# A change to a kernel

A Trainium2 kernel in Tile for eight cores. Each change is traced through the code before it is run; then its result is given, and at the end why.

## The inputs

From the reference program:

~~~python
kernel_name = 'mk_conv_preact_d2_conv_nchw192_r2_4ca40f'
~~~

The reference program's inputs, by name, type and shape, before any split over the cores:

~~~text
x: bfloat16 [4, 96, 128, 128]
L0_conv_ln_w: bfloat16 [96]
L0_conv_ln_b: bfloat16 [96]
L0_conv_q_w: bfloat16 [96, 96]
L0_conv_q_dw: bfloat16 [96, 1, 3, 3]
L0_conv_kv_w: bfloat16 [48, 96]
L0_conv_kv_dw: bfloat16 [48, 1, 3, 3]
L0_conv_proj_w: bfloat16 [96, 96]
L0_conv_temperature: bfloat16 [8, 1, 1]
L1_conv_w1: bfloat16 [96, 96, 1, 1]
L1_conv_w3: bfloat16 [96, 96, 3, 3]
L1_conv_w5: bfloat16 [96, 96, 5, 5]
L1_conv_wd: bfloat16 [96, 96, 3, 3]
L1_conv_wf: bfloat16 [96, 384, 1, 1]
~~~

## The kernel

This version passes the check below.

~~~python
import numpy as np
import concourse.bass as bass
import concourse.tile as tile
from concourse import mybir
from concourse.libnrt import (
    PhysicalAddress,
    get_dma_mask_from_physical,
    logical_to_physical_core_id,
)
from contextlib import ExitStack
BF = mybir.dt.bfloat16
F32 = mybir.dt.float32
ALU = mybir.AluOpType
AF = mybir.ActivationFunctionType
AX = mybir.AxisListType
ENG = mybir.EngineType
PSUM = bass.MemoryType.PSUM
C = 96
W = 128
HR = 64
GROUPS = [list(range(8))]
PROD = ((2, ((10, 5),)), (3, ((2, 6), (6, 7))), (0, ((0, 0), (11, 3))), (1, ((4, 2), (8, 4))))
NW = 8
UNITS = [(r, 8) for r in range(0, 56, 8)] + [(56, 4), (60, 4)]
ZW = 250
def input_shard_spec():
    return {"x": (("core_a", "core_b"), None, None, None)}
def _consts():
    import ml_dtypes
    bf = ml_dtypes.bfloat16
    gm = np.zeros((128, 2, 128), np.float32)
    for j in range(2):
        for p in range(128):
            c = (p if p < 96 else p - 32) if j == 0 else p % 64
            gm[c // 3 * 3 : c // 3 * 3 + 3, j, p] = 1.0 / (3 * 16384)
    gm = gm.reshape(128, 256)
    cen = np.zeros((128, 96), np.float32)
    cen[:96] = np.eye(96) - 1.0 / 96
    kid = np.zeros((128, 24), np.float32)
    kid[96:120] = np.eye(24)
    neg = np.zeros((128, 24), np.float32)
    neg[:48, 12:] = -1e30
    neg[48:96, :12] = -1e30
    rowm = np.zeros((128, 4), np.float32)
    for p in range(128):
        rowm[p, p // 32] = 1.0
    f32c = np.concatenate([gm, cen, kid, neg, rowm], axis=1)
    ident = np.eye(128, dtype=np.float32).astype(bf)
    selb = np.zeros((8, 1024 + 96), np.float32)
    for r in range(8):
        selb[r, r * 128 : r * 128 + 96] = 1.0
        selb[r, 1024 + r * 12 : 1024 + r * 12 + 12] = 1.0
    mask = np.zeros((8, 128, 2), np.float32)
    ones = np.zeros((8, 70, 130), np.float32)
    for r in range(8):
        mask[r, :, 0] = r % 2
        mask[r, :, 1] = 1 - r % 2
        ones[r, :, 1:129] = 1.0
        if r % 2 == 0:
            ones[r, :3] = 0.0
        else:
            ones[r, 67:] = 0.0
    return f32c, ident, selb.astype(bf), mask, ones.astype(bf)
def kernel(tc, ins, outs):
    nc = tc.nc
    V, S, T, P = nc.vector, nc.scalar, nc.tensor, nc.gpsimd
    x, out = ins["x"], outs[0]
    f32c_np, ident_np, selb_np, mask_np, ones_np = _consts()
    f32c_d = nc.inline_tensor(f32c_np, name="f32c")
    ident_d = nc.inline_tensor(ident_np, name="identc")
    selb_d = nc.inline_tensor(selb_np, name="selbc")
    mask_d = nc.inline_tensor(mask_np, name="maskc")
    ones_d = nc.inline_tensor(ones_np, name="onesc")
    pid = nc.sync.partition_id()
    half = pid % 2
    with ExitStack() as es:
        per = es.enter_context(tc.sbuf_pool(name="per", bufs=1))
        f32c = per.tile([128, 404], F32, name="f32c_t")
        ident = per.tile([128, 128], BF, name="ident")
        maskt = per.tile([128, 2], F32, name="mask_t")
        XA = per.tile([C, 68, 132], BF, name="XA")
        Wc = per.tile([128, 4, NW, C], BF, name="Wc")
        g2 = per.tile([128, 2, 2], F32, name="g2")
        nm2 = per.tile([C, 1], F32, name="nm2")
        eps5 = per.tile([128, 1], F32, name="eps5")
        Wp = per.tile([C, 2, NW, C], BF, name="Wp")
        MT = per.tile([128, 4, 128], BF, name="MT")
        VC = per.tile([128, 17, W], BF, name="VC")
        X = per.tile([C, 70, W], BF, name="X")
        gm = f32c[0:96, 0:256]
        cen = f32c[0:96, 256:352]
        kid = f32c[:, 352:376]
        negm = f32c[0:96, 376:400]
        rowm = f32c[:, 400:404]
        ps = es.enter_context(tc.tile_pool(name="ps", bufs=1, space=PSUM))
        def pa(name):
            return ps.tile([128, 2, 512], F32, name=name, tag="pa", bufs=2)
        def pb(name):
            return ps.tile([128, 512], F32, name=name, tag="pb", bufs=2)
        def pc(name):
            return ps.tile([128, 512], F32, name=name, tag="pc", bufs=1)
        acc = ps.tile([128, 512], F32, name="acc", tag="acc", bufs=1)
        ee = ExitStack()
        bufs = {}
        ea = ee.enter_context(tc.sbuf_pool(name="early", bufs=1))
        XR = ea.tile([128, 35, 2, 130], BF, name="XR")
        for tag, shape, n in (("TT", [128, 4, 4, 130], 3), ("g", [C, 8, W], 2), ("sq", [C, 8, W], 2)):
            for i in range(n):
                bufs[tag, i] = ea.tile(shape, BF, name=f"{tag}b{i}")
        VP = ea.tile([128, 68, 32], BF, name="VP")
        Z = ea.tile([128, HR, ZW], BF, name="Z")
        selb = ea.tile([8, 1120], BF, name="selb")
        sel = selb[:, 0:1024].rearrange("r (y c) -> r y c", y=8)
        sel8 = selb[:, 1024:1120]
        onesb = ea.tile([128, 1], BF, name="onesb")
        onesf = ea.tile([128, 96], F32, name="onesf")
        qw = ea.tile([C, C], BF, name="qw")
        kw = ea.tile([24, C], BF, name="kw")
        vw = ea.tile([24, C], BF, name="vw")
        dwb = ea.tile([97, 144, 9], BF, name="dwb")
        lnc = ea.tile([C, 2], BF, name="lnc")
        pw = ea.tile([C, C], BF, name="pw")
        tmp8 = ea.tile([8, 1], BF, name="tmp8")
        w1 = ea.tile([C, C], BF, name="w1")
        w3 = ea.tile([C, C, 9], BF, name="w3")
        w5 = ea.tile([C, C, 25], BF, name="w5")
        wd = ea.tile([C, C, 9], BF, name="wd")
        wf = ea.tile([C, 4 * C], BF, name="wf")
        dj = ea.tile([128, 4], F32, name="dj")
        V.memset(eps5[:], 1e-5)
        S.activation(dj[:, 0:1], eps5[:], AF.Sqrt)
        V.memset(onesb[:], 1.0)
        V.memset(XR[96:128], 0.0)
        V.memset(XR[0:96, :, :, 0:1], 0.0)
        V.memset(XR[0:96, :, :, 129:130], 0.0)
        xi = x[0]
        sp, aq = nc.sync, nc.scalar
        def flat2(ap):
            return ap.rearrange("c o a b -> (c o a b)")
        for k in range(4):
            sp.dma_start(out=X[:, 3 + 16 * k : 19 + 16 * k, :], in_=xi[:, bass.ds(half * 64 + 16 * k, 16), :])
        aq.dma_start(out=ident[:], in_=ident_d[:, :])
        aq.dma_start(out=qw[:], in_=ins["L0_conv_q_w"][:, :])
        aq.dma_start(out=kw[:], in_=ins["L0_conv_kv_w"][0:24, :])
        aq.dma_start(out=vw[:], in_=ins["L0_conv_kv_w"][24:48, :])
        aq.dma_start(out=lnc[:, 0:1], in_=ins["L0_conv_ln_w"][:].unsqueeze(1))
        aq.dma_start(out=lnc[:, 1:2], in_=ins["L0_conv_ln_b"][:].unsqueeze(1))
        aq.dma_start(out=f32c[:], in_=f32c_d[:, :])
        kvd = ins["L0_conv_kv_dw"]
        P.dma_start(out=dwb[:, 24:120, :].rearrange("p o t -> p (o t)"), in_=flat2(ins["L0_conv_q_dw"][:, :, :, :]).partition_broadcast(97))
        P.dma_start(out=dwb[:, 0:24, :].rearrange("p o t -> p (o t)"), in_=flat2(kvd[24:48, :, :, :]).partition_broadcast(97))
        P.dma_start(out=dwb[:, 120:144, :].rearrange("p o t -> p (o t)"), in_=flat2(kvd[0:24, :, :, :]).partition_broadcast(97))
        P.dma_start(out=selb[:], in_=selb_d[:, :])
        sp.dma_start(out=X[:, 0:3, :], in_=xi[:, bass.ds(half * 61, 3), :])
        sp.dma_start(out=X[:, 67:70, :], in_=xi[:, bass.ds(half * 61 + 64, 3), :])
        sp.dma_start(out=maskt[:], in_=mask_d[bass.ds(pid, 1), :, :].rearrange("o p m -> (o p) m"))
        sp.dma_start(
            out=XR[96:97].rearrange("p s t w -> p (s t w)"),
            in_=ones_d[bass.ds(pid, 1), :, :].rearrange("o h w -> o (h w)"),
        )
        sp.dma_start(out=wf[:], in_=ins["L1_conv_wf"][:, :, :, :].rearrange("o m a b -> o (m a b)"))
        sp.dma_start(out=w5[:], in_=ins["L1_conv_w5"][:, :, :, :].rearrange("o m a b -> o m (a b)"))
        sp.dma_start(out=w3[:], in_=ins["L1_conv_w3"][:, :, :, :].rearrange("o m a b -> o m (a b)"))
        sp.dma_start(out=wd[:], in_=ins["L1_conv_wd"][:, :, :, :].rearrange("o m a b -> o m (a b)"))
        sp.dma_start(out=w1[:], in_=ins["L1_conv_w1"][:, :, :, :].rearrange("o m a b -> o (m a b)"))
        sp.dma_start(out=pw[:], in_=ins["L0_conv_proj_w"][:, :])
        sp.dma_start(out=tmp8[:], in_=ins["L0_conv_temperature"][:, :, :].rearrange("h a b -> h (a b)"))
        def x_pixels(g):
            t = pa(f"xt{g}")
            for r in range(8):
                T.matmul(t[:, r // 4, (r % 4) * C : (r % 4 + 1) * C], lhsT=X[:, 3 + 8 * g + r, :], rhs=ident[0:C, 0:C], start=True, stop=True)
            S.copy(
                Z[:, 8 * g : 8 * g + 8, 0:C].rearrange("p (b r) c -> p b r c", b=2),
                t[:, :, 0 : 4 * C].rearrange("p b (r c) -> p b r c", r=4),
            )
        V.memset(Z[:, :, 96:97], 1.0)
        bst = ea.tile([C, 8, 6], F32, name="bst")
        for g in range(8):
            if g % 2 == 0:
                x_pixels(g)
                for r in range(8 * g, 8 * g + 8):
                    T.matmul(acc[0:96, 256:353], lhsT=Z[:, r, 0:C], rhs=Z[:, r, 0:97], start=(r == 0), stop=(r == 55))
            else:
                for q in range(2):
                    V.bn_stats(bst[:, g - 1 + q, :], X[:, 3 + 8 * g + 4 * q : 7 + 8 * g + 4 * q, :].rearrange("c h w -> c (h w)"))
        mv = ea.tile([C, 2], F32, name="mv")
        V.bn_aggr(mv[:], bst[:].rearrange("c k s -> c (k s)"))
        E1 = ea.tile([C, 2], F32, name="E1")
        R1 = ea.tile([C, 2], F32, name="R1")
        sx = ea.tile([C, 2], F32, name="sx")
        junk = ea.tile([128, 128], F32, name="junk")
        ex2 = ea.tile([C, 1], F32, name="ex2")
        own2 = ea.tile([C, 1], F32, name="own2")
        V.scalar_tensor_tensor(ex2[:], mv[:, 0:1], mv[:, 0:1], mv[:, 1:2], ALU.mult, ALU.add)
        V.scalar_tensor_tensor(junk[0:96, 0:96], acc[0:96, 256:352], 1.0, ident[0:96, 0:96], ALU.mult, ALU.mult, accum_out=own2[:])
        V.scalar_tensor_tensor(E1[:, 0:1], mv[:, 0:1], 4096.0, acc[0:96, 352:353], ALU.mult, ALU.add)
        V.scalar_tensor_tensor(E1[:, 1:2], ex2[:], 4096.0, own2[:], ALU.mult, ALU.add)
        def swap(dst, src, stream):
            with tc.collective(replica_groups=GROUPS, stream=stream, shared_outs=[dst], sems=1) as cc:
                for arm in tc.SwitchCoreId([ENG.Pool], n=128):
                    peer = logical_to_physical_core_id(arm.logical ^ 1)
                    pa_ = PhysicalAddress.from_phys(peer)
                    mask = get_dma_mask_from_physical(arm.pa.phys, peer)
                    cc.remote_dma(dst, src, remote_sem=cc.sems[0], pid=pa_.pnc, routing_id=pa_.rid, dma_engine_mask=mask)
                cc.wait_inc(cc.sems[0], 16, acquire=[dst])
        swap(R1[:], E1[:], "stats")
        V.tensor_tensor(sx[:], E1[:], R1[:], ALU.add)
        def group_norm(dst, sums, n, name):
            t = pb(name)
            for j in range(n):
                T.matmul(t[:, 2 * j : 2 * j + 2], lhsT=gm[:, j * 128 : (j + 1) * 128], rhs=sums, start=True, stop=True)
            tv = t[:, 0 : 2 * n].rearrange("p (j s) -> p j s", s=2)
            V.tensor_copy(dst[:, :, 0:1], tv[:, :, 0:1])
            nv = ea.tile([128, n, 1], F32, name=name + "v")
            nw = ea.tile([128, n, 1], F32, name=name + "w")
            V.tensor_tensor(nw[:], dst[:, :, 0:1], dst[:, :, 0:1], ALU.mult)
            V.tensor_tensor(nv[:], tv[:, :, 1:2], nw[:], ALU.subtract)
            V.tensor_scalar(nv[:], nv[:], 0.0, None, ALU.max)
            S.activation(nv[:], nv[:], AF.Sqrt, bias=eps5[:])
            V.reciprocal(dst[:, :, 1:2], nv[:])
        g1 = ea.tile([128, 1, 2], F32, name="g1")
        group_norm(g1, sx[:], 1, "gn1")
        b1 = ea.tile([C, 1], F32, name="b1")
        V.scalar_tensor_tensor(b1[:], g1[0:96, 0, 0:1], -1.0, g1[0:96, 0, 1:2], ALU.mult, ALU.mult)
        lnf = ea.tile([C, 2], F32, name="lnf")
        P.tensor_copy(lnf[:], lnc[:])
        L = ea.tile([C, 97], F32, name="L")
        P.tensor_scalar(L[:, 0:96], cen, lnf[:, 0:1], None, ALU.mult)
        P.tensor_copy(L[:, 96:97], lnf[:, 1:2])
        t = pb("wtp")
        T.matmul(t[0:96, 0:24], lhsT=vw[:], rhs=ident[0:24, 0:24], start=True, stop=True)
        T.matmul(t[0:96, 24:120], lhsT=qw[:], rhs=ident[0:96, 0:96], start=True, stop=True)
        T.matmul(t[0:96, 120:144], lhsT=kw[:], rhs=ident[0:24, 0:24], start=True, stop=True)
        WTf = ea.tile([C, 144], F32, name="WTf")
        S.copy(WTf[:], t[0:96, 0:144])
        t = pb("wat")
        T.matmul(t[0:97, 0:144], lhsT=L[:], rhs=WTf[:], start=True, stop=True)
        waT = ea.tile([97, 2, 144], F32, name="waT")
        for n, sc in enumerate((1.0, 0.5)):
            S.activation(waT[:, n, :], t[0:97, 0:144], AF.Copy, scale=sc)
        W12 = ea.tile([128, 4, 3, 144], BF, name="W12")
        P.memset(W12[96:128], 0.0)
        dwv = dwb[:].rearrange("p o (y x) -> p y x o", y=3)
        dws = ea.tile([97, 3, 3, 144], F32, name="dws")
        def wab(n):
            return waT[:, n : n + 1, :].to_broadcast([97, 3, 144])
        P.tensor_tensor(dws[:, 0], dwv[:, 0], dwv[:, 2], ALU.add)
        P.tensor_tensor(dws[:, 1], dws[:, 0], dwv[:, 1], ALU.add)
        P.tensor_tensor(dws[:, 2], dws[:, 0], dwv[:, 1], ALU.subtract)
        P.tensor_tensor(W12[0:97, 0], dwv[:, 0], wab(0), ALU.mult)
        P.tensor_tensor(W12[0:97, 1], dws[:, 1], wab(1), ALU.mult)
        P.tensor_tensor(W12[0:97, 2], dws[:, 2], wab(1), ALU.mult)
        P.tensor_tensor(W12[0:97, 3], dwv[:, 2], wab(0), ALU.mult)
        P.memset(Z[:, :, 241:250], 0.0)
        P.memset(VP[:, :, 24:32], 0.0)
        P.memset(MT[:, :, 96:128], 0.0)
        P.memset(XA[:, :, 0:2], 0.0)
        P.memset(XA[:, :, 130:132], 0.0)
        def ln_chunk(k):
            i0, n = (8 * k - 2, 8) if k else (0, 6)
            g = bufs["g", k % 2]
            sq = bufs["sq", k % 2]
            V.tensor_scalar(g[:, 0:n, :], X[:, i0 : i0 + n, :], g1[0:96, 0, 1:2], b1[:], ALU.mult, ALU.add)
            S.activation(sq[:, 0:n, :], g[:, 0:n, :], AF.Square)
            yield
            st = misc[:, 16 * (k % 2) : 16 + 16 * (k % 2)]
            for r in range(n):
                T.matmul(st[:, r : r + 1], lhsT=g[:, r, :], rhs=onesb[0:96, :], start=True, stop=True)
                T.matmul(st[:, n + r : n + r + 1], lhsT=sq[:, r, :], rhs=onesb[0:96, :], start=True, stop=True)
            s2 = ea.tile([128, 16], F32, name=f"s2{k}", tag="s2", bufs=2)
            va = ea.tile([128, 8], F32, name=f"va{k}", tag="va", bufs=2)
            mm = ea.tile([128, 8], F32, name=f"mm{k}", tag="mm", bufs=2)
            rr = ea.tile([128, 8], BF, name=f"rr{k}", tag="rr", bufs=2)
            V.tensor_scalar(s2[:, 0 : 2 * n], st[:, 0 : 2 * n], 1.0 / 96, None, ALU.mult)
            V.tensor_tensor(mm[:, 0:n], s2[:, 0:n], s2[:, 0:n], ALU.mult)
            V.tensor_tensor(va[:, 0:n], s2[:, n : 2 * n], mm[:, 0:n], ALU.subtract)
            V.tensor_scalar(va[:, 0:n], va[:, 0:n], 0.0, None, ALU.max)
            S.activation(va[:, 0:n], va[:, 0:n], AF.Sqrt, bias=eps5[:])
            with nc.allow_low_precision("scale of bf16 data"):
                V.reciprocal(rr[:, 0:n], va[:, 0:n])
            if k == 0:
                V.tensor_scalar(rr[:, 0:3], rr[:, 0:3], maskt[:, 0:1], None, ALU.mult)
            if k == 8:
                V.tensor_scalar(rr[:, 5:8], rr[:, 5:8], maskt[:, 1:2], None, ALU.mult)
            yield
            rt = misc[0:8, 128:256]
            T.matmul(rt[0:n], lhsT=rr[:, 0:n], rhs=ident[:], start=True, stop=True)
            rts = ea.tile([8, 128], BF, name=f"rts{k}", tag="rts", bufs=2)
            S.copy(rts[0:n, :], rt[0:n])
            yield
            for q in range(0, n, 4):
                m = min(4, n - q)
                bc = pb(f"bc{k}_{q}")
                for r in range(m):
                    T.matmul(bc[:, r * W : (r + 1) * W], lhsT=sel[0:n, q + r, :], rhs=rts[0:n, :], start=True, stop=True)
                V.tensor_tensor(
                    XR[0:96, (i0 + q) // 2 : (i0 + q + m) // 2, :, 1:129],
                    bc[0:96, 0 : m * W].rearrange("p (s t w) -> p s t w", t=2, w=W),
                    g[:, q : q + m, :].rearrange("p (s t) w -> p s t w", t=2),
                    ALU.mult,
                )
            r0, r1 = (4 * k - 2, 4 * k + 2) if k else (0, 2)
            n = r1 - r0
            TT = bufs["TT", k % 3]
            E0, E1 = XR[:, r0:r1, 0, :], XR[:, r0 + 1 : r1 + 1, 0, :]
            O0, O1 = XR[:, r0:r1, 1, :], XR[:, r0 + 1 : r1 + 1, 1, :]
            (V if k == 0 else P).tensor_tensor(TT[:, 0, 0:n, :], E0, E1, ALU.subtract)
            V.tensor_tensor(TT[:, 1, 0:n, :], O0, E1, ALU.add)
            V.tensor_tensor(TT[:, 2, 0:n, :], E1, O0, ALU.subtract)
            (V if k == 0 else P).tensor_tensor(TT[:, 3, 0:n, :], O1, O0, ALU.subtract)
            for r in range(r0, r1):
                pairs[r] = (TT, r - r0)
            yield
        pairs = {}
        def grams(r):
            if r in (0, 33):
                return
            for i in (2 * r - 2, 2 * r - 1):
                T.matmul(acc[:, 0:120], lhsT=Z[:, i, 121:249], rhs=Z[:, i, 121:241], start=(i == 0), stop=(i == 63), skip_group_check=True)
                T.matmul(acc[:, 128:153], lhsT=Z[:, i, 0:128], rhs=Z[:, i, 96:121], start=False, stop=(i == 63), skip_group_check=True)
        def qkv_pair(r):
            TT, i = pairs.pop(r)
            halo = r == 0 or r == 33
            n = 24 if halo else 144
            A = pa(f"A{r}")
            for comp, b, o in ((1, 1, 0), (2, 1, n), (0, 0, 0), (3, 0, n)):
                for dx in range(3):
                    T.matmul(A[:, b, o : o + n], lhsT=TT[:, comp, i, dx : dx + W], rhs=W12[:, comp, dx, 0:n], start=(dx == 0), stop=(dx == 2))
            ev = ea.tile([128, 4, 144], BF, name=f"ev{r}", tag="ev", bufs=3)
            uw = ea.tile([128, 2, 144], BF, name=f"uw{r}", tag="uw", bufs=3)
            S.copy(
                ev[:, :, 0:n].rearrange("p (b t) c -> p b t c", b=2),
                A[:, :, 0 : 2 * n].rearrange("p b (t c) -> p b t c", t=2),
            )
            V.tensor_tensor(uw[:, 0, 0:n], ev[:, 2, 0:n], ev[:, 3, 0:n], ALU.add)
            V.tensor_tensor(uw[:, 1, 0:n], ev[:, 2, 0:n], ev[:, 3, 0:n], ALU.subtract)
            h = 2 * r - 2
            dst = VP[:, 2 * r : 2 * r + 2, 0:24] if halo else Z[:, h : h + 2, 97:241]
            V.tensor_tensor(dst, ev[:, 0:2, 0:n], uw[:, :, 0:n], ALU.add)
            if not halo:
                P.tensor_copy(VP[:, 2 * r : 2 * r + 2, 0:24], Z[:, h : h + 2, 97:121])
        vdone = [0]
        def vt(upto):
            while 2 * vdone[0] + 2 <= upto:
                g0 = vdone[0]
                m = 2 if 2 * g0 + 4 <= upto else 1
                t = misc[:, 256:512]
                for i in range(m):
                    T.matmul(t[:, i * W : (i + 1) * W], lhsT=VP[:, 4 * (g0 + i) : 4 * (g0 + i) + 4, :].rearrange("p r c -> p (r c)"), rhs=ident[:], start=True, stop=True)
                S.copy(VC[:, g0 : g0 + m, :].rearrange("p g w -> p (g w)"), t[:, 0 : m * W])
                vdone[0] += m
        wfT = ea.tile([C, 4, C], BF, name="wfT")
        Wc0 = ea.tile([128, 4, NW, C], F32, name="Wc0")
        Wx = ea.tile([C, 2, NW, C], F32, name="Wx")
        def l1_weights(dx):
            if dx == 0:
                t = pb("wft")
                for b in range(4):
                    T.matmul(t[0:96, b * C : (b + 1) * C], lhsT=wf[:, b * C : (b + 1) * C], rhs=ident[0:C, 0:C], start=True, stop=True)
                S.copy(wfT[:], t[0:96, 0:384].rearrange("p (b c) -> p b c", b=4))
            t = pb(f"weff{dx}")
            for dy in range(5):
                terms = [(w5[:, :, dy * 5 + dx], 2)]
                if 1 <= dy <= 3 and 1 <= dx <= 3:
                    terms.append((w3[:, :, (dy - 1) * 3 + dx - 1], 1))
                if dy % 2 == 0 and dx % 2 == 0:
                    terms.append((wd[:, :, (dy // 2) * 3 + dx // 2], 3))
                if dy == 2 and dx == 2:
                    terms.append((w1[:], 0))
                for n, (wt, b) in enumerate(terms):
                    T.matmul(t[0:96, dy * C : (dy + 1) * C], lhsT=wt, rhs=wfT[:, b, :], start=(n == 0), stop=(n == len(terms) - 1))
            dst = Wx[:, dx - 3] if dx >= 3 else Wc0[0:96, dx]
            S.copy(dst[:, 0:5, :], t[0:96, 0 : 5 * C].rearrange("p (y c) -> p y c", y=5))
            hv = ea.tile([C, 3, C], F32, name=f"hv{dx}", tag="hv", bufs=2)
            P.tensor_tensor(hv[:, 2, :], dst[:, 0, :], dst[:, 2, :], ALU.add)
            P.tensor_tensor(hv[:, 0, :], hv[:, 2, :], dst[:, 1, :], ALU.add)
            P.tensor_tensor(hv[:, 1, :], hv[:, 2, :], dst[:, 1, :], ALU.subtract)
            P.tensor_scalar(dst[:, 5:7, :], hv[:, 0:2, :], 0.5, None, ALU.mult)
            P.tensor_tensor(dst[:, 7, :], dst[:, 4, :], dst[:, 3, :], ALU.subtract)
            if dx >= 3:
                nc.sync.dma_start(out=Wc0[96:128, dx - 3], in_=Wx[64:96, dx - 3])
                nc.sync.dma_start(out=Wc0[64 * (dx - 3) : 64 * (dx - 2), 3], in_=Wx[0:64, dx - 3])
        projT = ea.tile([C, C], BF, name="projT")
        temp = ea.tile([C, 1], F32, name="temp")
        def prep_misc():
            t = pb("prt")
            T.matmul(t[0:96, 0:96], lhsT=pw[:], rhs=ident[0:C, 0:C], start=True, stop=True)
            T.matmul(t[0:96, 96:97], lhsT=sel8, rhs=tmp8[:], start=True, stop=True)
            S.copy(projT[:], t[0:96, 0:96])
            S.copy(temp[:], t[0:96, 96:97])
            P.memset(onesf[:], 1.0)
        misc = pc("misc")
        lns = [ln_chunk(k) for k in range(9)]
        for _ in range(4):
            next(lns[0])
        next(lns[1])
        next(lns[1])
        for k in range(9):
            rs = range(4 * k - 2, 4 * k + 2) if k else range(0, 2)
            for n, r in enumerate(rs):
                qkv_pair(r)
                if k == 0:
                    next(lns[1])
                    if n == 1:
                        next(lns[2])
                elif k < 8:
                    if n == 0:
                        next(lns[k + 1])
                    elif n == 1:
                        next(lns[k + 1])
                    elif n == 2:
                        next(lns[k + 1])
                    elif k < 7:
                        next(lns[k + 2])
                if r >= 2:
                    grams(r - 2)
            if k >= 1:
                vt(rs[0])
            if k % 2 == 0 and k < 8:
                x_pixels(k + 1)
            if 1 <= k <= 5:
                l1_weights(k - 1)
            if k == 6:
                prep_misc()
        grams(32)
        grams(33)
        vt(34)
        EX = ea.tile([128, 50], F32, name="EX")
        RX = ea.tile([128, 50], F32, name="RX")
        V.memset(EX[:], 0.0)
        V.tensor_copy(EX[:, 0:24], acc[:, 96:120])
        V.scalar_tensor_tensor(junk[0:120, 0:120], acc[0:120, 0:120], 1.0, ident[0:120, 0:120], ALU.mult, ALU.mult, accum_out=EX[0:120, 24:25])
        V.tensor_copy(EX[:, 25:50], acc[:, 128:153])
        swap(RX[:], EX[:], "pair")
        SS = ea.tile([128, 50], F32, name="SS")
        V.tensor_tensor(SS[:], EX[:], RX[:], ALU.add)
        kd = ea.tile([128, 24], F32, name="kd")
        V.tensor_scalar(kd[96:120, :], kid[96:120, :], SS[96:120, 24:25], None, ALU.mult)
        t = pc("skk")
        T.matmul(t[0:96, 0:24], lhsT=onesf[96:120, 0:96], rhs=kd[96:120, :], start=True, stop=True)
        nrm = ea.tile([C, 25], F32, name="nrm")
        V.tensor_scalar(nrm[:, 24:25], SS[0:96, 24:25], 1e-24, None, ALU.max)
        V.tensor_scalar(nrm[:, 0:24], t[0:96, 0:24], 1e-24, None, ALU.max)
        S.activation(nrm[:], nrm[:], AF.Sqrt)
        S.activation(dj[0:96, 1:2], nrm[:, 24:25], AF.Exp, scale=0.0)
        inv = ea.tile([C, 25], F32, name="inv")
        V.reciprocal(inv[:], nrm[:])
        V.tensor_tensor(inv[:, 24:25], inv[:, 24:25], temp[:], ALU.mult)
        z = ea.tile([C, 24], F32, name="z")
        V.scalar_tensor_tensor(z[:], SS[0:96, 0:24], inv[:, 24:25], inv[:, 0:24], ALU.mult, ALU.mult)
        V.tensor_tensor(z[:], z[:], negm, ALU.add)
        mx = ea.tile([C, 1], F32, name="mx")
        V.tensor_reduce(mx[:], z[:], AX.X, ALU.max, negate=True)
        pe = ea.tile([C, 24], F32, name="pe")
        sm = ea.tile([C, 1], F32, name="sm")
        S.activation(pe[:], z[:], AF.Exp, bias=mx[:], accum_out=sm[:])
        ism = ea.tile([C, 1], F32, name="ism")
        V.reciprocal(ism[:], sm[:])
        AB = ea.tile([C, 4, 32], BF, name="AB")
        AS = ea.tile([C, 128], BF, name="AS")
        P.memset(AB[:], 0.0)
        P.memset(AS[:], 0.0)
        V.tensor_scalar(AB[:, :, 0:24], pe[:].unsqueeze(1).to_broadcast([C, 4, 24]), ism[:], None, ALU.mult)
        V.tensor_scalar(AS[:, 97:121], pe[:], ism[:], None, ALU.mult)
        t = pc("mt")
        T.matmul(t[:, 0:96], lhsT=AB[:].rearrange("c r j -> c (r j)"), rhs=projT[:], start=True, stop=True)
        T.matmul(t[:, 128:224], lhsT=AS[:], rhs=projT[:], start=True, stop=True)
        T.matmul(t[0:96, 256:280], lhsT=projT[:], rhs=AB[:, 0, 0:24], start=True, stop=True)
        MTs = ea.tile([128, C], F32, name="MTs")
        S.copy(MTs[96:128, :], t[96:128, 128:224])
        Mo = ea.tile([C, 24], F32, name="Mo")
        S.copy(Mo[:], t[0:96, 256:280])
        S.activation(dj[0:96, 2:3], Mo[:, 0:1], AF.Sqrt, scale=0.0)
        for r in range(4):
            V.tensor_scalar(MT[:, r, 0:96], t[:, 0:96], rowm[:, r : r + 1], None, ALU.mult)
        t = pb("ms")
        T.matmul(t[0:96, 0:25], lhsT=MTs[96:121, :], rhs=SS[96:121, 25:50], start=True, stop=True)
        sums = ea.tile([C, 2], F32, name="sums")
        u = ea.tile([C, 24], F32, name="u")
        du = ea.tile([C, 1], F32, name="du")
        V.scalar_tensor_tensor(u[:], SS[0:96, 26:50], 2.0, t[0:96, 1:25], ALU.mult, ALU.add)
        V.tensor_tensor(sums[:, 0:1], sx[:, 0:1], t[0:96, 0:1], ALU.add)
        V.scalar_tensor_tensor(junk[0:96, 0:24], u[:], 1.0, Mo[:], ALU.mult, ALU.mult, accum_out=du[:])
        V.tensor_tensor(sums[:, 1:2], sx[:, 1:2], du[:], ALU.add)
        group_norm(g2, sums[:], 2, "gn2")
        m2 = g2[0:96, 0, 0:1]
        V.tensor_scalar(nm2[:], m2, -1.0, None, ALU.mult)
        a0, a1 = g2[:, 0, 1:2], g2[:, 1, 1:2]
        S.activation(Wc[:, 0], Wc0[:, 0], AF.Copy, scale=a0)
        V.tensor_scalar(Wp[:, 0], Wx[:, 0], a0[0:96], None, ALU.mult)
        P.tensor_scalar(Wc[0:96, 2], Wc0[0:96, 2], a0[0:96], None, ALU.mult)
        S.activation(Wc[:, 1], Wc0[:, 1], AF.Copy, scale=a0)
        V.tensor_scalar(Wp[:, 1], Wx[:, 1], a0[0:96], None, ALU.mult)
        S.activation(Wc[:, 3], Wc0[:, 3], AF.Copy, scale=a1)
        ee.close()
        la = es.enter_context(tc.sbuf_pool(name="late", bufs=1))
        XP = XA[:].rearrange("p (s t) w -> p s t w", t=2)
        TAs = {}
        def x1_rows(gq):
            t = ps.tile([128, 512], F32, name=f"x1{gq}", tag="pc" if gq % 2 else "acc", bufs=1)
            for r in range(4):
                T.matmul(t[:, r * W : (r + 1) * W], lhsT=MT[:, r, :], rhs=VC[:, gq, :], start=True, stop=True)
            r0 = 4 * gq
            V.scalar_tensor_tensor(
                XA[:, r0 : r0 + 4, 2:130],
                t[0:96, 0:512].rearrange("p (r w) -> p r w", r=4),
                nm2[:],
                X[:, r0 + 1 : r0 + 5, :],
                ALU.add,
                ALU.add,
            )
            if gq == 0:
                V.tensor_scalar(XA[:, 0:2, 2:130], XA[:, 0:2, 2:130], maskt[0:96, 0:1], None, ALU.mult)
            if gq == 16:
                V.tensor_scalar(XA[:, 66:68, 2:130], XA[:, 66:68, 2:130], maskt[0:96, 1:2], None, ALU.mult)
        def combine(i):
            TA = la.tile([128, 2, 13, 132], BF, name=f"TA{i}", tag="TA", bufs=5)
            TAs[i] = TA
            s = 2 * i
            def E(o, n=2):
                return XP[:, s + o : s + o + n, 0, :]
            def O(o, n=2):
                return XP[:, s + o : s + o + n, 1, :]
            def D(j, n=2):
                return TA[0:96, 0, j : j + n, :]
            G = V if i < 1 else P
            G.tensor_tensor(D(10, 3), O(0, 3), E(1, 3), ALU.add)
            V.tensor_tensor(D(2), E(1), O(0), ALU.subtract)
            V.tensor_copy(D(6), E(2))
            V.tensor_tensor(D(0), E(0), E(1), ALU.subtract)
            P.tensor_tensor(D(4), O(1), O(0), ALU.subtract)
            G.tensor_tensor(D(8), E(2), O(2), ALU.add)
        def widen(i):
            TA = TAs[i]
            f0, f1 = (TA[:, j].rearrange("p i w -> p (i w)") for j in range(2))
            for r0, r1 in ((0, 4), (4, 8), (8, 13)):
                S.copy(f1[0:64, r0 * 132 : r1 * 132], f0[0:64, r0 * 132 : r1 * 132])
            for r0, r1 in ((0, 8), (8, 13)):
                V.tensor_copy(f1[64:128, r0 * 132 : r1 * 132 - 1], f0[0:64, r0 * 132 + 1 : r1 * 132])
            P.dma_start(out=f0[96:128, 0:1713], in_=f0[64:96, 3:1716])
        ys = [la.tile([128, 4 * C + 32], BF, name=f"y{i}") for i in range(3)]
        for y in ys:
            P.memset(y[:, 4 * C :], 0.0)
        gath = [
            nc.dram_tensor(f"gath{u}", [C, 7, n * W], BF)[:, :, :] if u < 2 else la.tile([C, 7, n * W], BF, name=f"gath{u}")[:]
            for u, (_, n) in enumerate(UNITS)
        ]
        def conv(i):
            TA = TAs.pop(i)
            ev = la.tile([128, 4, 2, C], BF, name=f"cev{i}", tag="cev", bufs=2)
            uw = la.tile([128, 2, 2, C], BF, name=f"cuw{i}", tag="cuw", bufs=2)
            t = pa(f"cv{i}")
            for pr in range(2):
                r = pr
                for blk, prods in PROD:
                    n, last = 0, (5 if i == 0 else 4) * len(prods) - 1
                    for i0, w in prods:
                        for j in range(5 if i == 0 else 4):
                            if j < 3:
                                kk = 96 if i == 0 or j == 2 else 128
                                lhsT, rhs = TA[0:kk, 0, i0 + r, j : j + W], Wc[0:kk, j, w, :]
                            elif i == 0:
                                lhsT, rhs = TA[0:96, 0, i0 + r, j : j + W], Wp[:, j - 3, w, :]
                            else:
                                lhsT, rhs = TA[:, 1, i0 + r, 3 : 3 + W], Wc[:, 3, w, :]
                            T.matmul(
                                t[:, pr, blk * C : (blk + 1) * C],
                                lhsT=lhsT,
                                rhs=rhs,
                                start=(n == 0),
                                stop=(n == last),
                            )
                            n += 1
                S.copy(ev[:, :, pr, :], t[:, pr, 0 : 4 * C].rearrange("p (b c) -> p b c", b=4))
            V.tensor_tensor(uw[:, 0], ev[:, 2], ev[:, 3], ALU.add)
            V.tensor_tensor(uw[:, 1], ev[:, 2], ev[:, 3], ALU.subtract)
            V.tensor_tensor(
                ys[i % 3][:, 0 : 4 * C],
                ev[:, 0:2].rearrange("p t r c -> p (t r c)"),
                uw[:].rearrange("p t r c -> p (t r c)"),
                ALU.add,
            )
        def finish(i):
            tt = pb(f"yt{i}")
            for r in range(4):
                b = (r % 2) * 2 + r // 2
                T.matmul(tt[:, r * W : (r + 1) * W], lhsT=ys[i % 3][:, b * C : b * C + 128], rhs=ident[:], start=True, stop=True)
            u = max(n for n, (r0, _) in enumerate(UNITS) if r0 <= 4 * i)
            o = 4 * i - UNITS[u][0]
            V.scalar_tensor_tensor(
                X[:, 4 * i : 4 * i + 4, :],
                tt[0:96, 0:512].rearrange("p (r w) -> p r w", r=4),
                m2,
                XA[:, 4 * i + 2 : 4 * i + 6, 2:130],
                ALU.add,
                ALU.add,
            )
            if o + 4 == UNITS[u][1]:
                ship(u)
        with tc.collective(replica_groups=GROUPS, shared_outs=gath, sems=len(UNITS)) as cc:
            def ship(u):
                for arm in tc.SwitchCoreId([ENG.Pool, ENG.SP], n=128):
                    rank = arm.logical % 8
                    base = arm.logical - rank
                    dst = logical_to_physical_core_id(base)
                    pa_ = PhysicalAddress.from_phys(dst)
                    flat = X[:, UNITS[u][0] : sum(UNITS[u]), :].rearrange("c h w -> c (h w)")
                    if rank != 0:
                        mask = get_dma_mask_from_physical(arm.pa.phys, dst)
                        cc.remote_dma(gath[u][:, rank - 1], flat, remote_sem=cc.sems[u], pid=pa_.pnc, routing_id=pa_.rid, dma_engine_mask=mask)
                    else:
                        if u == 0:
                            cc.wait_entry_barrier(synchronizes=[gath[0]])
                        tot = sum(
                            get_dma_mask_from_physical(logical_to_physical_core_id(base + s), dst).bit_count()
                            for s in range(1, 8)
                        )
                        p0, p1 = UNITS[u][0] * W, sum(UNITS[u]) * W
                        def dst_of(b):
                            return out[b].rearrange("c (f h) w -> c f (h w)", f=2)[:, :, p0:p1]
                        nc.sync.dma_start(out=dst_of(0)[:, 0], in_=flat)
                        cc.wait_inc(cc.sems[u], tot, acquire=[gath[u]])
                        nc.sync.dma_start(out=dst_of(0)[:, 1], in_=gath[u][:, 0])
                        for b in range(1, 4):
                            nc.sync.dma_start(out=dst_of(b), in_=gath[u][:, 2 * b - 1 : 2 * b + 1])
            x1_rows(0)
            for i in range(4):
                x1_rows(i + 1)
                combine(i)
                if i >= 2:
                    widen(i - 1)
            for i in range(16):
                conv(i)
                if i >= 1:
                    finish(i - 1)
                if i + 3 < 16:
                    widen(i + 3)
                if i + 5 < 17:
                    x1_rows(i + 5)
                if i + 4 < 16:
                    combine(i + 4)
            finish(15)
~~~

## The check

Each version is built for the chip and then run in the instruction-level simulator with its race detector on. The run must end, and the outputs must be finite and agree with the reference within bounds. A version can fail by a data race, a semaphore race, a deadlock, NaN or inf, wrong values, a read of memory that it has not written, or a refusal by the build. The simulator fills memory that was never written with NaN and refuses most reads of bytes that still belong to an earlier tile. Tile gives a tile its slot at its first write; tiles of one tag take their slots in the order in which the code first writes them, while other ready work may be reordered; a deadlock over slots is found when the kernel is built. The race detector takes semaphore waits and drains, with what follows from them, as order. Queue order serves between TensorE's matmuls and transposes, except in the row-tile case below; on another engine it does not order a compute instruction's write after an earlier compute instruction's read, whatever the distance. It also counts as data races, when nothing orders them, two engines on one PSUM bank and 32-partition quadrant, reads included; two matmuls from different row tiles of one tiling mode into one bank and quadrant; and two Pool instructions in which different Q7 cores both read or both write the same 16 partitions, the cores being counted from each operand's start partition. A wait on an engine's compute instruction covers its earlier compute instructions. Most reads of SBUF or PSUM bytes last written under another tensor's name are refused, padding included.

## Change 1, to the kernel above

~~~diff
--- before.py
+++ after.py
@@ -1,3 +1,4 @@
+import re
 import numpy as np
 import concourse.bass as bass
 import concourse.tile as tile
@@ -61,6 +62,24 @@
         else:
             ones[r, 67:] = 0.0
     return f32c, ident, selb.astype(bf), mask, ones.astype(bf)
+class _InOrder:
+    def __init__(self, tc, eng):
+        self.tc, self.eng = tc, eng
+    def __getattr__(self, name):
+        call = getattr(self.eng, name)
+        def run(*args, **kwargs):
+            bb = self.tc.nc.cur_bb.bb
+            prev = next((i for i in reversed(bb.instructions) if i.engine == self.eng.engine), None)
+            ins = call(*args, **kwargs)
+            if prev is not None:
+                outs = re.findall(r"sym_ap\((\w+)\)", prev.concise().split(" in=")[0])
+                reads = ins.ins.concise().split(" in=")[1]
+                waits = self.eng.engine != ENG.PE and any(f"({o})" in reads for o in outs)
+                kind = mybir.DependencyClass.Sync if waits else mybir.DependencyClass.NoSync
+                reason = mybir.DependencyReason.DATA
+                self.tc.add_manual_dep(ins.ins, prev.name, mybir.DependencyInfo(kind, reason), reason="order")
+            return ins
+        return run
 def kernel(tc, ins, outs):
     nc = tc.nc
     V, S, T, P = nc.vector, nc.scalar, nc.tensor, nc.gpsimd
@@ -494,14 +513,15 @@
         S.activation(Wc[:, 3], Wc0[:, 3], AF.Copy, scale=a1)
         ee.close()
         la = es.enter_context(tc.sbuf_pool(name="late", bufs=1))
+        oV, oS, oT, oP = (_InOrder(tc, e) for e in (V, S, T, P))
         XP = XA[:].rearrange("p (s t) w -> p s t w", t=2)
         TAs = {}
         def x1_rows(gq):
             t = ps.tile([128, 512], F32, name=f"x1{gq}", tag="pc" if gq % 2 else "acc", bufs=1)
             for r in range(4):
-                T.matmul(t[:, r * W : (r + 1) * W], lhsT=MT[:, r, :], rhs=VC[:, gq, :], start=True, stop=True)
+                oT.matmul(t[:, r * W : (r + 1) * W], lhsT=MT[:, r, :], rhs=VC[:, gq, :], start=True, stop=True)
             r0 = 4 * gq
-            V.scalar_tensor_tensor(
+            oV.scalar_tensor_tensor(
                 XA[:, r0 : r0 + 4, 2:130],
                 t[0:96, 0:512].rearrange("p (r w) -> p r w", r=4),
                 nm2[:],
@@ -510,9 +530,9 @@
                 ALU.add,
             )
             if gq == 0:
-                V.tensor_scalar(XA[:, 0:2, 2:130], XA[:, 0:2, 2:130], maskt[0:96, 0:1], None, ALU.mult)
+                oV.tensor_scalar(XA[:, 0:2, 2:130], XA[:, 0:2, 2:130], maskt[0:96, 0:1], None, ALU.mult)
             if gq == 16:
-                V.tensor_scalar(XA[:, 66:68, 2:130], XA[:, 66:68, 2:130], maskt[0:96, 1:2], None, ALU.mult)
+                oV.tensor_scalar(XA[:, 66:68, 2:130], XA[:, 66:68, 2:130], maskt[0:96, 1:2], None, ALU.mult)
         def combine(i):
             TA = la.tile([128, 2, 13, 132], BF, name=f"TA{i}", tag="TA", bufs=5)
             TAs[i] = TA
@@ -523,21 +543,22 @@
                 return XP[:, s + o : s + o + n, 1, :]
             def D(j, n=2):
                 return TA[0:96, 0, j : j + n, :]
-            G = V if i < 1 else P
+            G = oV if i < 1 else oP
             G.tensor_tensor(D(10, 3), O(0, 3), E(1, 3), ALU.add)
-            V.tensor_tensor(D(2), E(1), O(0), ALU.subtract)
-            V.tensor_copy(D(6), E(2))
-            V.tensor_tensor(D(0), E(0), E(1), ALU.subtract)
-            P.tensor_tensor(D(4), O(1), O(0), ALU.subtract)
+            oV.tensor_tensor(D(2), E(1), O(0), ALU.subtract)
+            oV.tensor_copy(D(6), E(2))
+            oV.tensor_tensor(D(0), E(0), E(1), ALU.subtract)
+            oP.tensor_tensor(D(4), O(1), O(0), ALU.subtract)
             G.tensor_tensor(D(8), E(2), O(2), ALU.add)
-        def widen(i):
+        def widen(i, part):
             TA = TAs[i]
             f0, f1 = (TA[:, j].rearrange("p i w -> p (i w)") for j in range(2))
-            for r0, r1 in ((0, 4), (4, 8), (8, 13)):
-                S.copy(f1[0:64, r0 * 132 : r1 * 132], f0[0:64, r0 * 132 : r1 * 132])
-            for r0, r1 in ((0, 8), (8, 13)):
-                V.tensor_copy(f1[64:128, r0 * 132 : r1 * 132 - 1], f0[0:64, r0 * 132 + 1 : r1 * 132])
-            P.dma_start(out=f0[96:128, 0:1713], in_=f0[64:96, 3:1716])
+            if part == 0:
+                oS.dma_start(out=f0[96:128, 0:1713], in_=f0[64:96, 3:1716])
+                for r0, r1 in ((0, 8), (8, 13)):
+                    oV.tensor_copy(f1[64:128, r0 * 132 : r1 * 132 - 1], f0[0:64, r0 * 132 + 1 : r1 * 132])
+            for r0, r1 in ((0, 4), (4, 8)) if part == 0 else ((8, 13),):
+                oS.copy(f1[0:64, r0 * 132 : r1 * 132], f0[0:64, r0 * 132 : r1 * 132])
         ys = [la.tile([128, 4 * C + 32], BF, name=f"y{i}") for i in range(3)]
         for y in ys:
             P.memset(y[:, 4 * C :], 0.0)
@@ -545,36 +566,42 @@
             nc.dram_tensor(f"gath{u}", [C, 7, n * W], BF)[:, :, :] if u < 2 else la.tile([C, 7, n * W], BF, name=f"gath{u}")[:]
             for u, (_, n) in enumerate(UNITS)
         ]
-        def conv(i):
-            TA = TAs.pop(i)
-            ev = la.tile([128, 4, 2, C], BF, name=f"cev{i}", tag="cev", bufs=2)
-            uw = la.tile([128, 2, 2, C], BF, name=f"cuw{i}", tag="cuw", bufs=2)
-            t = pa(f"cv{i}")
-            for pr in range(2):
-                r = pr
-                for blk, prods in PROD:
-                    n, last = 0, (5 if i == 0 else 4) * len(prods) - 1
-                    for i0, w in prods:
-                        for j in range(5 if i == 0 else 4):
-                            if j < 3:
-                                kk = 96 if i == 0 or j == 2 else 128
-                                lhsT, rhs = TA[0:kk, 0, i0 + r, j : j + W], Wc[0:kk, j, w, :]
-                            elif i == 0:
-                                lhsT, rhs = TA[0:96, 0, i0 + r, j : j + W], Wp[:, j - 3, w, :]
-                            else:
-                                lhsT, rhs = TA[:, 1, i0 + r, 3 : 3 + W], Wc[:, 3, w, :]
-                            T.matmul(
-                                t[:, pr, blk * C : (blk + 1) * C],
-                                lhsT=lhsT,
-                                rhs=rhs,
-                                start=(n == 0),
-                                stop=(n == last),
-                            )
-                            n += 1
-                S.copy(ev[:, :, pr, :], t[:, pr, 0 : 4 * C].rearrange("p (b c) -> p b c", b=4))
-            V.tensor_tensor(uw[:, 0], ev[:, 2], ev[:, 3], ALU.add)
-            V.tensor_tensor(uw[:, 1], ev[:, 2], ev[:, 3], ALU.subtract)
-            V.tensor_tensor(
+        convs = {}
+        def conv(i, pr):
+            TA = TAs[i]
+            if pr == 0:
+                convs[i] = (
+                    la.tile([128, 4, 2, C], BF, name=f"cev{i}", tag="cev", bufs=2),
+                    la.tile([128, 2, 2, C], BF, name=f"cuw{i}", tag="cuw", bufs=2),
+                    pa(f"cv{i}"),
+                )
+            ev, uw, t = convs[i]
+            r = pr
+            for blk, prods in PROD:
+                n, last = 0, (5 if i == 0 else 4) * len(prods) - 1
+                for i0, w in prods:
+                    for j in range(5 if i == 0 else 4):
+                        if j < 3:
+                            kk = 96 if i == 0 or j == 2 else 128
+                            lhsT, rhs = TA[0:kk, 0, i0 + r, j : j + W], Wc[0:kk, j, w, :]
+                        elif i == 0:
+                            lhsT, rhs = TA[0:96, 0, i0 + r, j : j + W], Wp[:, j - 3, w, :]
+                        else:
+                            lhsT, rhs = TA[:, 1, i0 + r, 3 : 3 + W], Wc[:, 3, w, :]
+                        oT.matmul(
+                            t[:, pr, blk * C : (blk + 1) * C],
+                            lhsT=lhsT,
+                            rhs=rhs,
+                            start=(n == 0),
+                            stop=(n == last),
+                        )
+                        n += 1
+            oS.copy(ev[:, :, pr, :], t[:, pr, 0 : 4 * C].rearrange("p (b c) -> p b c", b=4))
+        def inverse(i):
+            ev, uw, _ = convs.pop(i)
+            oV.tensor_tensor(uw[:, 0], ev[:, 2], ev[:, 3], ALU.add)
+            oV.tensor_tensor(uw[:, 1], ev[:, 2], ev[:, 3], ALU.subtract)
+            oV.tensor_tensor(
                 ys[i % 3][:, 0 : 4 * C],
                 ev[:, 0:2].rearrange("p t r c -> p (t r c)"),
                 uw[:].rearrange("p t r c -> p (t r c)"),
@@ -584,10 +611,10 @@
             tt = pb(f"yt{i}")
             for r in range(4):
                 b = (r % 2) * 2 + r // 2
-                T.matmul(tt[:, r * W : (r + 1) * W], lhsT=ys[i % 3][:, b * C : b * C + 128], rhs=ident[:], start=True, stop=True)
+                oT.matmul(tt[:, r * W : (r + 1) * W], lhsT=ys[i % 3][:, b * C : b * C + 128], rhs=ident[:], start=True, stop=True)
             u = max(n for n, (r0, _) in enumerate(UNITS) if r0 <= 4 * i)
             o = 4 * i - UNITS[u][0]
-            V.scalar_tensor_tensor(
+            oV.scalar_tensor_tensor(
                 X[:, 4 * i : 4 * i + 4, :],
                 tt[0:96, 0:512].rearrange("p (r w) -> p r w", r=4),
                 m2,
@@ -628,15 +655,24 @@
                 x1_rows(i + 1)
                 combine(i)
                 if i >= 2:
-                    widen(i - 1)
-            for i in range(16):
-                conv(i)
+                    widen(i - 1, 0)
+                    widen(i - 1, 1)
+            x1_rows(5)
+            for i in range(17):
+                if i >= 2:
+                    finish(i - 2)
+                if i + 3 < 16:
+                    widen(i + 3, 0)
+                if i < 16:
+                    conv(i, 0)
                 if i >= 1:
-                    finish(i - 1)
-                if i + 3 < 16:
-                    widen(i + 3)
-                if i + 5 < 17:
-                    x1_rows(i + 5)
+                    inverse(i - 1)
                 if i + 4 < 16:
                     combine(i + 4)
+                if i + 3 < 16:
+                    widen(i + 3, 1)
+                if i + 6 < 17:
+                    x1_rows(i + 6)
+                if i < 16:
+                    conv(i, 1)
             finish(15)
~~~

### Trace

1. The hunks, in order.
 - Import of `re`; new class `_InOrder`, which wraps an engine and adds one manual edge from the last instruction of that engine in `cur_bb` to each new one. The edge is Sync if an output name of the earlier one stands among the reads of the new one (never on PE), else NoSync.
 - `oV, oS, oT, oP` are made after `ee.close()`, and `x1_rows`, `combine`, `widen`, `conv` and `finish` use them.
 - `widen(i, part)`: the shift DMA moves from `P` to `oS`; part 0 holds the DMA, both V copies and S copies of rows 0 to 8; part 1 holds rows 8 to 13.
 - `conv(i, pr)` does one row of the pair; `inverse(i)` is split off; `convs` keeps `cev`, `cuw`, `cv`.
 - Loops: `x1_rows(5)` is hoisted, 17 trips run, and `finish` lags by two.

2. Does `combine` read XA rows that are written first? `combine(i)` has s=2i and reads at most pair s+3, so rows up to 4i+7; it needs `x1_rows(i+1)`. Prologue: combine(3) follows x1_rows(4). Trip 0: combine(4) reads rows up to 23, and x1_rows(5) has written 20 to 23. Trip 5: combine(9) needs x1_rows(10), issued in trip 4 as `x1_rows(i + 6)`. Trip 11: combine(15) needs x1_rows(16), issued in trip 10 with its mask. All producers come first.

3. Is each TA complete before its conv? Prologue trips 2 and 3 run both parts of widen for 1 and 2. Trip 0 widens 3, trip 12 widens 15, each after its `combine` one trip earlier. TA0 is never widened, and conv(0) uses five taps with `kk = 96`, so it reads only `TA[0:96, 0]`. For i≥1, taps 0 and 1 with 128 partitions read columns up to 128; the DMA fills flat 0 to 1712, and row 12 column 128 is 1584+128=1712. `f1[64:128]` leaves 1055 and 1715 unwritten; both are column 131, while conv reads `3 : 3 + W`, columns up to 130. No unwritten byte is read.

4. Slots, with every engine now held to trace order. TA has five: combine(5) in trip 1 takes TA0's slot and needs conv(0,1), traced in trip 0. combine(15) in trip 11 needs TA10, whose conv ended in trip 10. `cev` has two: conv(2,0) needs cev0, whose reader `inverse(0)` is in trip 1. `cuw` is first written in `inverse`, in order. `cv{i}` on tag pa, two slots: conv(2,0) waits for the S copies of conv(0,*). pb has two: yt2 waits for the V read of yt0, two trips earlier. x1 tiles alternate: x1_rows(7) on pc needs the V read of x1_rows(5), traced before the loop. Every wait points at something earlier in the trace, and every manual edge points the same way.

5. Can that still make a cycle? The trace itself is one legal order for all edges and slot releases, so there is none among the ordered instructions. `TAs` no longer pops, but releases depend on accessors, not on the dictionary. Rank 0's waits inside `ship` need other cores' data only; those cores get there without rank 0's later work beyond the entry barrier that already existed.

6. ys and X. `inverse(i-1)` writes ys[(i-1)%3] and `finish(i-2)` reads another of the three; the previous reader of that buffer, finish(i-4), is two trips back. Trip 16 runs finish(14), inverse(15), then finish(15): all 16 finishes occur once and `ship` sees units 0 to 8 in order. `finish(i)` writes X rows 4i to 4i+3; `x1_rows` readers of these are gq=i-1 and i, long traced.

7. The dangerous part: could a NoSync manual edge stand in for a needed Sync edge between neighbours on V, S or P? It is taken here that it might. Read-after-write neighbours get Sync through the name test:
 - x1(0) then the in-place mask on XA; x1(1) then combine(0); `uw[:, 1]` then the ys write; consecutive widen copies (TA in both).
 - x1(i+6) then finish(i-1): XA is in both, Sync.
 - DMA then S copy: TA in both, so the copy even waits for the DMA.
 
 The remaining question is write-after-read or write-after-write, which the name test does not look for.

8. V neighbours with only such a hazard. Combine's last V op then x1: V reads of combine(0) end at row 7 and x1_rows(2) writes rows 8 to 11; disjoint. uw0 then uw1: halves of cuw, disjoint. ys write then combine D(2): different tiles. finish (writes X, reads XA) then widen or `inverse`: no shared bytes. D(2), D(6), D(0): separate TA rows. D(0) then finish once x1 has ended: X against XA and TA, disjoint.

9. S neighbours: conv copy, DMA, two copies, conv copy, widen copy, conv copy. The conv copy writes cev and reads cv; the next DMA touches TA. conv(i,0) then conv(i,1) copies write different `pr` parts. P neighbours: D(10), D(4), D(8) write rows 10-12, 4-5, 8-9 and only read XA. Slot reuse never falls on neighbours: TA(i-1)'s last V and S readers are several instructions before TA(i+4). Hazards between non-neighbours keep Tile's own edges.

10. PE has NoSync only, and reads no PSUM. Matmuls with K of 96 and 128 all start at partition 0, so no differing row tiles arise; queue order serves for writes into one bank. conv(i,1) writes the other bank of cv while S reads bank 0. Waits across engines are not touched by same-engine edges.

11. Is the DMA on ACT legal? It is a plain bf16 SBUF to SBUF copy with no cast, and 32 partitions spread over 16 engines, a few descriptors each; the Trainium skill's DMA page gives SP and ACT as the issuers of plain copies. Source partitions 64-95 and destination 96-127 do not overlap. The 6-byte start is a multiple of the 2-byte element, which satisfies the SBUF alignment rule. Pool cores: all operands of the `oP` instructions start at partition 0, so there each core stays on its own partitions.

12. Neighbours across `ship`: the last Pool instruction may be a remote DMA, or none if the block has changed. The Pool op that follows writes TA and reads XA, the remote DMA reads X; no hazard either way. The text format that `concise()` returns, and how `cur_bb` moves in `SwitchCoreId`, are not printed and stay unjudged.

13. Weighing: no certain fault was found. The riskiest access is the neighbour pair whose tracked wait a NoSync edge might displace; `any(f"({o})" in reads for o in outs)` closes the read-after-write cases and the disjoint ranges of steps 8 and 9 close the rest. The forecast is a pass, with a small doubt left over builder internals.

Verdict before the run: it passes the check (chance of passing: 79 in 100).

### Result

The version passed the check.

## Why change 1 passed

A near version read memory that it had not written, or went out of bounds:

~~~text
concourse.bass_interp.WorkerFailure: Worker process crashed during simulation: 1 (exit code 1), 2 (exit code 1), 3 (exit code 1), 4 (exit code 1)
Worker 1 raised RuntimeError: Attempt to read data for sbuf tensor XA_102 (id: 9) accessed memory that's partially uninitialized
(The other workers' errors are in this exception's `raised`, and on stderr.)
~~~

From that version to this one:

~~~diff
--- before.py
+++ after.py
@@ -1,2 +1,3 @@
+import re
 import numpy as np
 import concourse.bass as bass
@@ -68,5 +69,15 @@
         call = getattr(self.eng, name)
         def run(*args, **kwargs):
-            return self.tc.keep_in_program_order(call(*args, **kwargs))
+            bb = self.tc.nc.cur_bb.bb
+            prev = next((i for i in reversed(bb.instructions) if i.engine == self.eng.engine), None)
+            ins = call(*args, **kwargs)
+            if prev is not None:
+                outs = re.findall(r"sym_ap\((\w+)\)", prev.concise().split(" in=")[0])
+                reads = ins.ins.concise().split(" in=")[1]
+                waits = self.eng.engine != ENG.PE and any(f"({o})" in reads for o in outs)
+                kind = mybir.DependencyClass.Sync if waits else mybir.DependencyClass.NoSync
+                reason = mybir.DependencyReason.DATA
+                self.tc.add_manual_dep(ins.ins, prev.name, mybir.DependencyInfo(kind, reason), reason="order")
+            return ins
         return run
 def kernel(tc, ins, outs):
@@ -647,4 +658,5 @@
                     widen(i - 1, 0)
                     widen(i - 1, 1)
+            x1_rows(5)
             for i in range(17):
                 if i >= 2:
@@ -660,6 +672,6 @@
                 if i + 3 < 16:
                     widen(i + 3, 1)
-                if i + 5 < 17:
-                    x1_rows(i + 5)
+                if i + 6 < 17:
+                    x1_rows(i + 6)
                 if i < 16:
                     conv(i, 1)
~~~

The change could most easily have broken at the rows of XA that `combine` reads. `O(2)` in `combine(i)` reaches pair 2i+3, row 4i+7, so `combine(i)` needs `x1_rows(i + 1)`. The prologue ends after `x1_rows(4)`, which writes rows 16 to 19. Trip 0 then traces `combine(4)`, which reads up to row 23. The hoisted `x1_rows(5)` writes rows 20 to 23 first, and `x1_rows(i + 6)` keeps one group ahead: trip 4 writes group 10 for `combine(9)` in trip 5, and trip 10 writes group 16 for `combine(15)` in trip 11.

The near version has no `x1_rows(5)` before the loop and calls `x1_rows(i + 5)` after `combine(i + 4)`. Its trip 0 reads rows 20 to 23 before their writer. Tile takes dependencies in trace order, so no edge can put a later write first. The message says `XA` was "partially uninitialized"; the reader is likely a Pool or Vector instruction of `combine(4)`. "Partially" fits, since `P.memset` filled columns 0:2 and 130:132. The starting kernel was protected because `x1_rows(i + 5)` stood before `combine(i + 4)`. The rule comes from the code and the message.

The `_InOrder` lines differ too, but they do not move a write ahead of its read in the trace.

On a chip. No chip run of this version is shown, and a pass in the simulator leaves that open.

The trace in hindsight. The forecast was right, and step 2 decided it: its reach of 4i+7, rows 20 to 23 and groups 10 and 16 recount correctly, and they name the line whose absence broke the near version.

One overstatement, in step 4: "with every engine now held to trace order". Four are wrapped, `(V, S, T, P)`; SP is not, and `P.memset(y[:, 4 * C :], 0.0)` stays plain. The slot argument does not need more.

Step 7 lists pairs as read-after-write that share only a tile's name. Consecutive widen copies read `f0` and write `f1`, the shift DMA writes partitions 96 to 127 while the S copy reads 0 to 63, and `x1_rows(i + 6)` and `finish(i - 1)` touch different rows of `XA`. The name test makes those edges Sync, but no byte written by the first is read by the second, so nothing there depended on it.

Step 12 left `concise()` and the movement of `cur_bb` open, and step 7 assumed a NoSync edge might displace a tracked one. The pass settles that these did no harm in the simulator; it does not show how the builder merges edges.

To carry over. When a software-pipelined loop is reordered, recompute the last row each consumer reads and check that its producer's call stands earlier in the trace, the first trip after the prologue above all.
